# A change to a kernel

A Trainium2 kernel in Tile. Each change is traced through the code before it is run; then its result is given, and at the end why.

## The inputs

From the reference program:

~~~python
kernel_name = 'mk_sandwich_d2_jaxref_r8_4a3301'
~~~

The reference program's inputs, by name, type and shape:

~~~text
L0_attn_x: float32 [2, 1024, 128]
L0_attn_Wq: float32 [512, 128]
L0_attn_Wk: float32 [512, 128]
L0_attn_Wv: float32 [1024, 128]
L0_ffn_gate_w: float32 [8, 128]
L0_ffn_w1: float32 [8, 128, 128]
L0_ffn_b1: float32 [8, 128]
L0_ffn_w2: float32 [8, 128, 128]
L0_ffn_b2: float32 [8, 128]
L0_ffn_w3: float32 [8, 128, 128]
L0_ffn_b3: float32 [8, 128]
L0_ffn_sw1: float32 [256, 128]
L0_ffn_sw2: float32 [256, 128]
L0_ffn_sw3: float32 [128, 256]
L1_attn_Wq: float32 [128, 128]
L1_attn_bq: float32 [128]
L1_attn_Wk: float32 [128, 128]
L1_attn_bk: float32 [128]
L1_attn_Wv: float32 [128, 128]
L1_attn_bv: float32 [128]
L1_attn_Wo: float32 [128, 128]
L1_attn_bo: float32 [128]
L1_ffn_wqkv: float32 [2, 128, 1536]
L1_ffn_q_scale: float32 [2, 64]
L1_ffn_k_scale: float32 [2, 64]
L1_ffn_wo: float32 [2, 512, 128]
L1_ffn_ln_g: float32 [2, 128]
L1_ffn_ln_b: float32 [2, 128]
L1_ffn_w1: float32 [2, 128, 682]
L1_ffn_b1: float32 [2, 682]
L1_ffn_w2: float32 [2, 341, 128]
L1_ffn_b2: float32 [2, 128]
~~~

## The kernel

This version passes the check below. Parts that the changes do not touch are left out, as marked.

~~~python
from contextlib import ExitStack
from itertools import chain
import numpy as np
import concourse.bass as bass
import concourse.tile as tile
from concourse import mybir
from concourse._compat import with_exitstack
F32 = mybir.dt.float32
F32R = mybir.dt.float32r
F16 = mybir.dt.float16
BF16 = mybir.dt.bfloat16
I32 = mybir.dt.int32
AF = mybir.ActivationFunctionType
ALU = mybir.AluOpType
AX = mybir.AxisListType
PSUM = bass.MemoryType.PSUM
ENGINES = [getattr(mybir.EngineType, n) for n in ("PE", "DVE", "Activation", "Pool")]
B, N, D = 2, 1024, 128
NT = N // 128
EPS = 1e-5
NEG = -1e30
VSCALE = 256.0
OSCALE = 64.0
class Core:
    def __init__(self, tc, A):
        self.tc, self.nc, self.A = tc, tc.nc, A
    def pool(self, name, bufs, side, **kw):
        return self.tc.tile_pool(name=name, bufs=bufs, side=side, reuse_waits="tile", **kw)
    def psum(self, name, bufs):
        return self.tc.tile_pool(name=name, bufs=bufs, space=PSUM, reuse_waits="tile")
    def f(self, ap):
        return ap.bitcast(F32)
    def mm3(self, out, lh, ll, rh, rl, start=True, stop=True, **kw):
        mm = self.nc.tensor.matmul
        mm(out, lh, rh, start=start, stop=False, **kw)
        mm(out, lh, rl, start=False, stop=False, **kw)
        mm(out, ll, rh, start=False, stop=stop, **kw)
    def rsqrt(self, pool, x, n, low):
        nc = self.nc
        nc.vector.tensor_scalar(x, x, low, None, ALU.max)
        y = pool.tile([128, n], F32, name="rs_y")
        z = pool.tile([128, n], F32, name="rs_z")
        yi = y.bitcast(I32)
        nc.vector.tensor_scalar(yi, x.bitcast(I32), 1, None, ALU.arith_shift_right)
        nc.vector.tensor_scalar(yi, yi, -1.0, float(0x5F3759DF), ALU.mult, ALU.add)
        for _ in range(3):
# ... lines 47 to 49 left out
        return y
    def exp_tables(self, after=None):
        with ExitStack() as es:
            if after is not None:
                es.enter_context(self.tc.issue_after(after.ins))
            self.nc.scalar.preload_act_table_set("natural_log_exp_and_others")
    def ln_stats(self, pool, src, T=NT, newton=False):
        nc = self.nc
        st = pool.tile([128, T, 6], F32, name="ln_st")
        mv = pool.tile([128, T, 2], F32, name="ln_mv")
        for t in range(T):
            nc.vector.bn_stats(st[:, t, :], src(t))
            nc.vector.bn_aggr(mv[:, t, :], st[:, t, :])
        rs = pool.tile([128, T], F32, name="ln_rs")
        nc.vector.tensor_scalar(rs, mv[:, :, 1], EPS, None, ALU.add)
        if newton:
            return mv, self.rsqrt(pool, rs, T, EPS)
        rstd = pool.tile([128, T], F32, name="ln_rstd")
        nc.gpsimd.tensor_tensor(rstd, rs, self.nhalf[:, :T], ALU.pow)
        return mv, rstd
    def ln_apply(self, dst, src, mv, rstd, t):
        return self.nc.vector.tensor_scalar(dst, src, mv[:, t, 0:1], rstd[:, t : t + 1], ALU.subtract, ALU.mult)
    def ln_scalar(self, pool, xs, mv, rstd):
        nb = pool.tile([128, len(xs)], F32, name="ln_nb")
        self.nc.vector.scalar_tensor_tensor(nb, mv[:, :, 0], -1.0, rstd, ALU.mult, ALU.mult)
        for t, x in enumerate(xs):
            self.nc.scalar.activation(x, x, AF.Identity, scale=rstd[:, t : t + 1], bias=nb[:, t : t + 1])
    def ln_tokens(self, pool, src, name):
        mv, rstd = self.ln_stats(pool, lambda t: src[:, t, :])
        xn = pool.tile([128, NT, D], F32, name=name)
        for t in range(NT):
            self.ln_apply(xn[:, t, :], src[:, t, :], mv, rstd, t)
        return xn
    def ln_to(self, pool, dst, src, mv, rstd, scalar=False):
        if scalar:
            T = len(dst)
            nb = pool.tile([128, T], F32, name="ln_nb")
            self.nc.vector.scalar_tensor_tensor(nb, mv[:, :T, 0], -1.0, rstd[:, :T], ALU.mult, ALU.mult)
        for t, y in enumerate(dst):
            if scalar:
                self.nc.scalar.activation(y, src(t), AF.Identity, scale=rstd[:, t : t + 1], bias=nb[:, t : t + 1])
            else:
                self.ln_apply(y, src(t), mv, rstd, t)
    def add_ln(self, pool, X, src, T=NT, t0=0, y=None, scalar=False):
        nc = self.nc
        mv, rstd = self.ln_stats(pool, src, T)
        if y is None:
            y = pool.tile([128, T, D], F32, name="ln_y")
        self.ln_to(pool, [y[:, t, :] for t in range(T)], src, mv, rstd, scalar)
        nc.vector.tensor_tensor(X[:, t0 : t0 + T, :], X[:, t0 : t0 + T, :], y, ALU.add)
    def split_r(self, hi, lo, src):
        a = self.nc.scalar.copy(hi, src)
        return a, self.nc.vector.tensor_tensor(lo, src, self.f(hi) if hi.dtype == F32R else hi, ALU.subtract)
    def transposed(self, ps_pool, xn, c):
        ps = ps_pool.tile([128, 512], F32, name="sm")
        for i in range(4):
            self.nc.tensor.transpose(ps[:, 128 * i : 128 * i + 128], xn[:, 4 * c + i, :], self.ident)
        return ps
    def split_T(self, pool, ps_pool, xn, name):
        h = pool.tile([128, N], F32R, name=name + "h")
        l = pool.tile([128, N], F32R, name=name + "l")
        for c in range(2):
            ps = self.transposed(ps_pool, xn, c)
            s = slice(512 * c, 512 * c + 512)
            self.split_r(h[:, s], l[:, s], ps)
        return h, l
def phase1(k, X):
    nc, A = k.nc, k.A
    H, R = 8, 64
    QSCALE = 16.0
    MSCALE = 64.0
    with ExitStack() as es:
        pool = lambda name, bufs: es.enter_context(k.pool(name, bufs, "left"))
        wp = pool("p1w", 1)
        xp = pool("p1x", 1)
# ... lines 125 to 130 left out
        ps_sm = k.ps_sm
        big = lambda: ps_big.tile([128, 2, 512], F32, name="big")
        flat = lambda ps: ps.rearrange("p a n -> p (a n)")
        w = tp.tile([128, 2, 512], F32, name="w")
        nc.sync.dma_start(w, A["t_wqk"])
        wqh = tp.tile([128, 2, 512], F16, name="wqh")
        wql = tp.tile([128, 2, 512], F16, name="wql")
        wv = tp.tile([128, H, D], F32, name="wv")
        wvh = wp.tile([128, H, D], F16, name="wvh")
        wvl = wp.tile([128, H, D], F16, name="wvl")
        V = [[wp.tile([128, NT, 2, D + 1], F16, name=f"V{i}{n}") for n in "hl"] for i in range(2)]
        mz = [wp.tile([128, 4, 128], F16, name=f"mz{i}") for i in range(2)]
        ones = wp.tile([128, 128], F16, name="ones")
        def scaled(hi, lo, src, scale):
            a = nc.scalar.activation(hi, src, AF.Copy, scale=scale)
            return a, nc.vector.scalar_tensor_tensor(lo, src, scale, hi, ALU.mult, ALU.subtract)
        S = {}
        def tokens(b):
            xn = tp.tile([128, NT, D], F32, name="xn")
            xTh, xTl = x2.tile([128, N], F16, name="xTh"), x2.tile([128, N], F16, name="xTl")
            for c in range(2):
                src = X[:, NT * b + 4 * c : NT * b + 4 * c + 4, :]
                mv, rstd = k.ln_stats(x2, lambda t: src[:, t, :], 4, False)
                k.ln_to(x2, [xn[:, 4 * c + t, :] for t in range(4)], lambda t: src[:, t, :], mv, rstd, scalar=b == 1)
                s = slice(512 * c, 512 * c + 512)
                yield
                hi, _ = k.split_r(xTh[:, s], xTl[:, s], k.transposed(ps_sm, xn, c))
                S["first"] = S.get("first", hi)
            S["x", b] = xTh, xTl
        def project(pair, which):
            b, a = pair // 4, pair % 4
            xTh, xTl = S["x", b]
            ps = big()
            ws = slice(128 * a, 128 * a + 128)
            for c in range(2):
                s = slice(512 * c, 512 * c + 512)
                k.mm3(ps[:, c, :], wqh[:, which, ws], wql[:, which, ws], xTh[:, s], xTl[:, s])
            n = "qk"[which]
            hi, lo = qp.tile([128, N], F16, name=n + "h"), qp.tile([128, N], F16, name=n + "l")
            S[n, pair] = hi, lo
            scaled(hi, lo, flat(ps), QSCALE / VSCALE)
        def values_of(pair, c):
            b, a = pair // 4, pair % 4
            xTh, xTl = S["x", b]
            vh, vl = V[pair % 2]
            ps = big().rearrange("p a (t n) -> p (a t) n", t=2)
            hs = slice(2 * a, 2 * a + 2)
            for i in range(4):
                ts = slice(512 * c + 128 * i, 512 * c + 128 * i + 128)
                k.mm3(ps[:, i, :], xTh[:, ts], xTl[:, ts], wvh[:, hs, :], wvl[:, hs, :])
            src = ps.rearrange("p t (e d) -> p t e d", e=2)
            s = slice(4 * c, 4 * c + 4)
            k.split_r(vh[:, s, :, :D], vl[:, s, :, :D], src)
        rows = (slice(0, 64), slice(64, 128))
        def maxima(n):
            u, i = n // 8, n % 8
            pair, t, c = u // 2, 4 * (u % 2) + i // 2, i % 2
            qh, kh = S["q", pair][0], S["k", pair][0]
            ps = big()
            for e, r in enumerate(rows):
                nc.tensor.matmul(ps[:, e, :], qh[r, 128 * t : 128 * t + 128], kh[r, 512 * c : 512 * c + 512], start=True, stop=True)
            if i == 0:
                S["n", u] = up.tile([128, 4, 2, 2], F32, name="nm")
            S["red"] = nc.vector.tensor_reduce(S["n", u][:, i // 2, c, :], ps, AX.X, ALU.max, negate=True)
            if i == 7:
                negated(u)
        def negated(u):
            nm = S.pop(("n", u))
            nb = up.tile([128, 4, 2], F32, name="nb")
            nc.vector.tensor_tensor(nb, nm[:, :, 0, :], nm[:, :, 1, :], ALU.min)
            nc.vector.tensor_scalar(mz[u % 2][:, :, 0:128:64], nb, 1.0 / MSCALE, None, ALU.mult)
        def as_rows(u):
            z = mz[u % 2]
            ps = ps_sm.tile([128, 512], F32, name="sm")
            for i in range(4):
                nc.tensor.matmul(ps[:, 128 * i : 128 * i + 128], z[:, i, :], k.ident16, start=True, stop=True)
            S["m", u] = up.tile([128, 512], F16, name="mrow")
            nc.scalar.copy(S["m", u], ps)
        def scores(n):
# ... lines 210 to 212 left out
            ks, qs = slice(128 * j, 128 * j + 128), slice(512 * c, 512 * c + 512)
            st = big()
            for i, (l, r) in enumerate(((kh, qh), (kh, ql), (kl, qh), (ones, m))):
                for e, d in enumerate(rows):
# ... lines 217 to 219 left out
            p = pp.tile([128, 2, 512], F32, name="p", bufs=3)
            S["exp"] = nc.scalar.activation(p, st, AF.Exp, scale=QSCALE**-2)
            hl = pp.tile([128, 2, 2, 512], F16, name="hl", bufs=18)
# ... lines 223 to 225 left out
        def values(n):
            u, i = n // 8, n % 8
            pair, c, e = u // 2, u % 2, i % 2
            t = 4 * c + i // 2
            vh, vl = V[pair % 2]
            S["u", n] = po = ps_u.tile([128, D + 1], F32, name="pu") if n % 2 else ps_sm.tile([128, D + 1], F32, name="sm")
            ts = slice(128 * (t % 4), 128 * (t % 4) + 128)
            for j in range(NT):
                hl = S["p", 8 * u + j]
                k.mm3(po, hl[:, 0, e, ts], hl[:, 1, e, ts], vh[:, j, e, :], vl[:, j, e, :], start=j == 0, stop=j == NT - 1)
        def accumulate(n):
            u, i = n // 8, n % 8
            pair, c, e = u // 2, u % 2, i % 2
            b, h, t = pair // 4, 2 * (pair % 4) + e, 4 * c + i // 2
            po = S.pop(("u", n))
            ri = up.tile([128, 1], F32, name="ri")
            nc.vector.reciprocal(ri, po[:, D : D + 1])
            acc = k.acc
            if h == 0:
                nc.vector.tensor_scalar(acc[:, t, :], po[:, :D], ri, None, ALU.mult)
            else:
                nc.vector.scalar_tensor_tensor(acc[:, t, :], po[:, :D], ri, acc[:, t, :], ALU.mult, ALU.add)
            if h == H - 1 and i == 7:
                finish = lambda pool: k.add_ln(pool, X, lambda t: acc[:, 4 * c + t, :], 4, NT * b + 4 * c, scalar=True)
                if b == 0:
                    S["finish"] = finish
                else:
                    k.later.append(finish)
        steps = B * H // 2 * 16
        nc.gpsimd.memset(ones, MSCALE)
        for i in range(2):
            nc.gpsimd.memset(mz[i], 0.0)
            nc.gpsimd.memset(V[i][0][:, :, :, D : D + 1], VSCALE)
            nc.gpsimd.memset(V[i][1][:, :, :, D : D + 1], 0.0)
        for _ in tokens(0):
            pass
        scaled(wqh, wql, w, VSCALE)
        with k.tc.issue_after(S["first"].ins):
            nc.scalar.dma_start(wv, A["t_wv"])
            k.rest(nc.scalar)
        yield "main"
        ps_big = es.enter_context(k.psum("p1b", 3))
        ps_u = es.enter_context(k.psum("p1u", 1))
        for i in range(2):
            project(0, i)
        done = 0
        ahead = 12
        lag = 9
        last = {}
        def queue(f, *args):
            traced = nc.cur_bb.bb.instructions
            start = len(traced)
            with ExitStack() as after:
                for i in last.values():
                    after.enter_context(k.tc.issue_after(i))
                f(*args)
            for i in traced[start:]:
                if i.engine in ENGINES:
                    last[i.engine] = i
        def behind(f, *args):
            with ExitStack() as after:
                for i in last.values():
                    after.enter_context(k.tc.issue_after(i))
                f(*args)
        for m in range(steps + lag + 1):
            if m == 0:
                while done < 8:
                    queue(maxima, done)
                    done += 1
                queue(as_rows, 0)
                behind(scaled, wvh, wvl, wv, VSCALE)
            if m < steps:
                queue(scores, m)
            if m == 30:
                more = tokens(1)
            if m in (30, 36, 42):
                behind(next, more, None)
            if m == 100:
                projecting.close()
            while done < min(steps, m + 1 + ahead):
                queue(maxima, done)
                done += 1
            if 0 <= m - lag - 1 < steps:
                queue(accumulate, m - lag - 1)
                if "finish" in S:
                    behind(S.pop("finish"), xp)
            if 0 <= m - lag < steps:
                queue(values, m - lag)
            if m % 8 == 4 and m + 4 < steps:
                queue(as_rows, m // 8 + 1)
            if m % 16 in (1, 3) and m // 16 + 1 < B * H // 2:
                queue(project, m // 16 + 1, m % 16 // 2)
            if m in (2, 4):
                queue(values_of, 0, m // 2 - 1)
            if m % 16 in (13, 15) and m // 16 + 1 < B * H // 2:
                queue(values_of, m // 16 + 1, m % 16 // 2 - 6)
            if m in (72, 80, 88) or m >= 101 and m % 2 == 0:
                behind(k.tick)
def np_halves(w):
    v = w.rearrange("p t d -> p (t d)")
    return [v[:, 512 * i : 512 * i + 512].rearrange("p (t d) -> p t d", d=64) for i in range(2)]
def phase2(k, X):
    nc, A = k.nc, k.A
    E = 8
    with ExitStack() as es:
        pool = lambda name, bufs: es.enter_context(k.pool(name, bufs, "right"))
        sp = pool("p2s", 1)
        gp = pool("p2g", 1)
        dp = es.enter_context(k.tc.tile_pool(name="p2d", bufs=2, space=bass.MemoryType.DRAM))
        ps_sm = k.ps_sm
        big = lambda: ps_big.tile([128, 2, 512], F32, name="big")
        flat = lambda ps: ps.rearrange("p a n -> p (a n)")
        work = lambda: gp.tile([128, NT, 128], F32, name="work")
        gb = sp.tile([128, 4 * E], F32, name="gb")
# ... lines 340 to 343 left out
        W = {}
        def load(pool, n, m, raw, split=nc.vector):
            w = raw[:, :m, :]
            nc.sync.dma_start(w, A["t_" + n])
            h, l = pool.tile([128, m, D], F32R, name=n + "h"), pool.tile([128, m, D], F32R, name=n + "l")
            nc.scalar.copy(h, w)
            split.tensor_tensor(l, w, k.f(h), ALU.subtract)
            W[n] = h, l
        S = {}
        def tokens(b, xp):
            Xb = X[:, NT * b : NT * b + NT, :]
            mv, rstd = k.ln_stats(gp, lambda t: Xb[:, t, :])
            yield
            xn = work()
            xT = xp.tile([128, N], F32, name="xT")
            xTh = xp.tile([128, N], F32R, name="xTh")
            xTl = xp.tile([128, N], F32R, name="xTl")
            S[b] = xT, xTh, xTl
            for c in range(2):
                for t in range(4 * c, 4 * c + 4):
                    k.ln_apply(xn[:, t, :], Xb[:, t, :], mv, rstd, t)
                yield
                s = slice(512 * c, 512 * c + 512)
                ps = k.transposed(ps_sm, xn, c)
                nc.scalar.copy(xT[:, s], ps)
                k.split_r(xTh[:, s], xTl[:, s], xT[:, s])
                yield
        def gates(b, xp):
            xT = S[b][0]
            ps = ps_sm.tile([128, NT, E], F32, name="sm")
            for t in range(NT):
                nc.tensor.matmul(ps[:, t, :], xT[:, 128 * t : 128 * t + 128], gwT, start=True, stop=True)
            m = gp.tile([128, NT], F32, name="m")
            nc.vector.tensor_reduce(m, ps, AX.X, ALU.max)
            bc = lambda ap: ap.unsqueeze(2).to_broadcast([128, NT, E])
            lg = gp.tile([128, NT, E], F32, name="lg")
            nc.vector.tensor_tensor(lg, ps, bc(m), ALU.subtract)
            ex = gp.tile([128, NT, E], F32, name="ex")
            nc.scalar.activation(ex, lg, AF.Exp)
            yield
            nc.vector.tensor_reduce(m, ex, AX.X, ALU.add)
            ri = gp.tile([128, NT], F32, name="ri")
            nc.vector.reciprocal(ri, m)
            sc = gp.tile([128, NT, E], F32, name="sc")
            nc.vector.tensor_tensor(sc, ex, bc(ri), ALU.mult)
            cmp, c2 = (work_.rearrange("p t (i e) -> p t i e", e=E) for work_ in np_halves(work()))
            mine = sc.unsqueeze(3).to_broadcast([128, NT, E, E])
            other = sc.unsqueeze(2).to_broadcast([128, NT, E, E])
            nc.vector.tensor_tensor(cmp, other, mine, ALU.is_gt)
            nc.vector.tensor_tensor(c2, other, mine, ALU.is_equal)
            yield
            nc.vector.tensor_tensor(c2, c2, k.tri.unsqueeze(1).to_broadcast([128, NT, E, E]), ALU.mult)
            nc.vector.tensor_tensor(cmp, cmp, c2, ALU.add)
            rank = gp.tile([128, NT, E], F32, name="rank")
            nc.vector.tensor_reduce(rank, cmp, AX.X, ALU.add)
            rows = work()
            nc.gpsimd.memset(rows, 0.0)
            for o in (0, 32):
                nc.vector.tensor_scalar(rows[:, :, o : o + E], rank, 1.5, None, ALU.is_lt)
            nc.vector.tensor_tensor(rows[:, :, 64 : 64 + E], sc, rows[:, :, 0:E], ALU.mult)
            yield
            rT = xp.tile([128, N], F32R, name="rT")
            sT = gp.tile([128, N], F32, name="sT")
            for c in range(2):
                s = slice(512 * c, 512 * c + 512)
                ps = k.transposed(ps_sm, rows, c)
                nc.scalar.copy(rT[0:64, s], ps[0:64, :])
                nc.scalar.copy(sT[64 : 64 + E, s], ps[64 : 64 + E, :])
                yield
            sd = dp.tile([E, N], F32, name="sd")
            nc.sync.dma_start(sd, sT[64 : 64 + E, :])
            S[b] += rT, sd
        b3n = sp.tile([128, D], F32, name="b3n")
        b3r = sp.tile([128, D], F32R, name="b3r")
        b3s = sp.tile([128, E, D], F32R, name="b3s")
        def biases():
            nc.gpsimd.memset(b3n, 0.0)
            nc.sync.dma_start(b3n[0:E, :], A["L0_ffn_b3"])
            nc.sync.dma_start(b3n[32 : 32 + E, :], A["L0_ffn_b3"])
            nc.vector.tensor_copy(b3r, b3n)
            nc.vector.tensor_tensor(b3r[32:64, :], b3n[32:64, :], k.f(b3r[32:64, :]), ALU.subtract)
            bc = lambda ap, d: ap.unsqueeze(d).to_broadcast([128, E, D])
            nc.vector.tensor_tensor(b3s, bc(k.f(b3r), 1), bc(k.bsel, 2), ALU.mult)
        for n in ("sw", "w1", "w3"):
            load(sp, n, 6 if n == "sw" else E, work(), nc.gpsimd)
# ... lines 429 to 431 left out
        yield
        yield from tokens(0, x0)
        yield from gates(0, x0)
        yield "main"
        ps_big = es.enter_context(k.psum("p2b", 3))
        xp = pool("p2z", 2)
        vp = pool("p2v", 2)
        op = pool("p2o", 2)
        wp = pool("p2w", 1)
        x1 = pool("p2y", 1)
        def outs(b):
            S[b] += (xp.tile([128, N], F32, name="yT"),)
        wl = lambda n, i: (W[n][0][:, i, :], W[n][1][:, i, :])
        def product(ps, w, hi, lo, start=True):
            for c in range(2):
                s = slice(512 * c, 512 * c + 512)
                k.mm3(ps[:, c, :], *w, hi[:, s], lo[:, s], start=start)
        def tile_of(name, dt=F32, **kw):
            return vp.tile([128, N], dt, name=name, **kw)
        def fetch(b, e):
            if e >= 0:
                sb = tile_of("sb")
                S["dma"] = nc.sync.dma_start(sb, S[b][4][e, :].partition_broadcast(128))
                S["s", b, e] = sb
        def stage_a(b, e):
            xT, xTh, xTl = S[b][:3]
            if e < 0:
                S["x", b, e] = xTh, xTl
                return
            xs = tile_of("xs")
            nc.vector.tensor_tensor(xs, xT, S.pop(("s", b, e)), ALU.mult)
            xh, xl = tile_of("xh", F32R, bufs=3), tile_of("xl", F32R, bufs=3)
            nc.scalar.copy(xh, xs)
            S["xl"] = nc.gpsimd.tensor_tensor(xl, xs, k.f(xh), ALU.subtract)
            S["x", b, e] = xh, xl
# ... lines 467 to 491 left out
        def stage_c(b, e):
# ... lines 493 to 502 left out
            y = op.tile([128, N], F32, name="y")
            nc.vector.scalar_tensor_tensor(y, flat(p2), b2(e), x3, ALU.add, ALU.mult)
            (nc.gpsimd if e % 2 else nc.vector).tensor_tensor(yT, yT, y, ALU.add)
        def finish(b):
            yT = S[b][5]
            for c in range(2):
                ps = ps_sm.tile([128, 4, 128], F32, name="sm")
                for i in range(4):
                    t = 4 * c + i
                    nc.tensor.transpose(ps[:, i, :], yT[:, 128 * t : 128 * t + 128], k.ident)
                k.add_ln(xp, X, lambda t: ps[:, t, :], 4, NT * b + 4 * c)
        units = [(b, e) for b in range(B) for e in range(-2, E)]
        n = len(units)
        ahead = chain(tokens(1, x1), gates(1, x1))
        for i in range(-2, n + 3):
            if i == -2:
                load(wp, "w2", E, work(), nc.gpsimd)
# ... lines 520 to 529 left out
            if i == 2:
                for f in k.later:
                    f(xp)
                k.later.clear()
            if i >= 2:
                next(ahead, 0)
                next(ahead, 0)
            for b in range(B):
# ... lines 538 to 542 left out
def phase3(k, X):
    nc, A = k.nc, k.A
    G, HD = 4, 8
    with ExitStack() as es:
        pool = lambda name, bufs: es.enter_context(k.pool(name, bufs, "left"))
        cp = pool("p3c", 1)
        xp = pool("p3x", 1)
        ps_sm = k.ps_sm
        work = lambda: xp.tile([128, NT, D], F32, name="work")
        causal = cp.tile([128, 2, 128], BF16, name="causal")
        nc.gpsimd.dma_start(causal, A["c_causal"])
        identb = cp.tile([128, 128], BF16, name="identb")
        nc.vector.tensor_copy(identb, k.ident)
        pick = cp.tile([128, 4], F32, name="pick")
        nc.sync.dma_start(pick, A["c_pick3"])
        bias = cp.tile([96, 2, G], F32, name="bias")
# ... lines 559 to 561 left out
        bvo = cp.tile([128, 2, D], F32, name="bvo")
# ... lines 563 to 565 left out
        for i, n in enumerate("qk"):
            w = work().rearrange("p t d -> p (t d)")[:, : G * 96].rearrange("p (g m) -> p g m", g=G)
            nc.sync.dma_start(w, A["t_wqk3"][:, i])
            h = cp.tile([128, G, 96], F32R, name=n + "wh")
            l = cp.tile([128, G, 96], F32R, name=n + "wl")
# ... lines 571 to 576 left out
        for n in "vo":
            w = work()[:, 0, :]
            nc.sync.dma_start(w, A["L1_attn_W" + n])
            h = cp.tile([128, D], F32R, name=f"w{n}h")
            l = cp.tile([128, D], F32R, name=f"w{n}l")
# ... lines 582 to 584 left out
        S = {}
        def tokens(b):
            Xb = X[:, NT * b : NT * b + NT, :]
            mv, rstd = k.ln_stats(xp, lambda t: Xb[:, t, :])
            yield
            xn = work()
            xTh = xp.tile([128, N], F32R, name="xTh")
            xTl = xp.tile([128, N], F32R, name="xTl")
            S["x", b] = xTh, xTl
            for c in range(2):
                for t in range(4 * c, 4 * c + 4):
                    k.ln_apply(xn[:, t, :], Xb[:, t, :], mv, rstd, t)
                yield
                ps = k.transposed(ps_sm, xn, c)
                s = slice(512 * c, 512 * c + 512)
                k.split_r(xTh[:, s], xTl[:, s], ps)
                yield
        yield from tokens(0)
        yield "main"
        wp = pool("p3w", 1)
# ... lines 605 to 612 left out
        def bank():
            turn[0] += 1
            other = turn[0] * 3 % 6 < 3 and not turn[1]
            return pz.tile([128, 512], F32, name="bankz") if other else pb.tile([128, 512], F32, name="bank")
        of = (vp, wp)
        V = [of[i].tile([128, NT, 16, HD + 1], F32, name=f"V{i}") for i in range(2)]
        V16 = [of[i].tile([128, NT, 16, 32], F16, name=f"W{i}") for i in range(2)]
        mx = wp.tile([128, G, NT, 32], F16, name="mx")
        nc.sync.dma_start(mx, A["c_mx3"])
        mx2 = wp.tile([128, 2, 4, 4], F16, name="mx2")
        ao = [k.acc, wp.tile([128, NT, D], F32, name="ao")]
# ... lines 624 to 627 left out
        def values_of(b):
            xTh, xTl = S["x", b]
            for c in range(2):
                ps = ps_sm.tile([128, 4, D], F32, name="sm")
# ... lines 632 to 641 left out
        def make(u, n):
# ... lines 643 to 646 left out
            stk = qp.tile([128, N], F16, name=n + "st", bufs=3 if n == "q" else 1)
# ... lines 648 to 656 left out
            if n == "k":
                kz = qp.tile([128, 4, N], F16, name="kz")
# ... lines 659 to 687 left out
        def max_rows(u, c):
            if c:
                m = mx[:, u % G, 4:8, :].rearrange("p t (a r) -> p t a r", r=8)[:, :, :, 6]
                nc.vector.tensor_tensor(m, m, mx2[:, u % 2, :, :], ALU.min)
            ps = bank()
            for t in range(4 * c, 4 * c + 4):
                s = slice(128 * (t % 4), 128 * (t % 4) + 128)
                nc.tensor.matmul(ps[96:128, s], mx[:, u % G, t, :], k.ident16, start=True, stop=True, tile_position=(0, 96))
            nc.scalar.copy(S["q", u][96:128, 512 * c : 512 * c + 512], ps[96:128, :])
        order = [(0, j) for j in range(4)] + [(1, j) for j in range(8)]
        def scores(n):
# ... lines 699 to 704 left out
            pt = pp.tile([128, 4, 512], F32, name="pt")
# ... lines 706 to 714 left out
            if n % 2 == 0:
                hl = pp.tile([128, 2, 4, 512], F16, name="hl", bufs=2)
# ... lines 717 to 719 left out
        def values(n):
            u = n // 12
            b, g = u // G, u % G
            c, j = order[n % 12]
            if j == 0:
                S["o"] = ps_u.tile([128, 512], F32, name="pu")
            po = S["o"]
            pt, hl, s, w = S.pop(("p", n))
            parts = [(V[b], lambda a: pt[:, a, :w])]
            if hl is not None:
                parts = [(V16[b], lambda a, i=i: hl[:, i, a, :w]) for i in (1, 0)]
            for i, (v, of_head) in enumerate(parts):
                for a in reversed(range(4)):
                    nc.tensor.matmul(
                        po[32 * a : 32 * a + v.shape[3], s - 512 * c : 512],
                        v[:, j, 4 * g + a, :],
                        of_head(a),
                        start=j == 0 and i == 0,
                        stop=j == 4 * c + 3 and i == len(parts) - 1,
                        tile_position=(0, 32 * a),
                    )
            if j == 4 * c + 3:
                ot = op.tile([128, 512], F32, name="ot")
                nc.scalar.copy(ot, po)
                S["ot", n] = ot
        def outputs(n):
# ... lines 746 to 750 left out
            ps = ps_sm.tile([128, 4, 4, 32], F32, name="sm")
            for i in range(4):
                nc.tensor.transpose(ps[:, i, :, :], ot[:, 128 * i : 128 * i + 128], k.ident)
            ri = op.tile([128, 4, 4], F32, name="ri")
# ... lines 755 to 757 left out
            low = op.tile([128, 4, 4, HD], F32, name="low")
# ... lines 759 to 763 left out
        def finish(b, c):
            oh = op.tile([128, 512], F32R, name="oh", bufs=1)
            ol = op.tile([128, 512], F32R, name="ol", bufs=1)
            k.split_r(oh, ol, k.transposed(ps_sm, ao[b], c))
            ps = ps_sm.tile([128, 4, D], F32, name="sm")
            for i in range(4):
                ts = slice(128 * i, 128 * i + 128)
                k.mm3(ps[:, i, :], oh[:, ts], ol[:, ts], *wvo["o"])
            y = op.tile([128, 4, D], F32, name="y")
            nc.vector.tensor_tensor(y, ps, bvo[:, 1, :].unsqueeze(1).to_broadcast([128, 4, D]), ALU.add)
            k.add_ln(op, X, lambda t: y[:, t, :], 4, NT * b + 4 * c, y=y)
# ... lines 775 to 781 left out
        done = 0
        later = chain(tokens(1), values_of(1))
# ... lines 784 to 807 left out
def phase4(k, X):
    nc, A = k.nc, k.A
    H, HD, HID = 8, 64, 341
    with ExitStack() as es:
        pool = lambda name, bufs: es.enter_context(k.pool(name, bufs, "right"))
        cp = pool("p4c", 1)
        ps_sm = k.ps_sm
        mask = cp.tile([128, 2, 128], BF16, name="mask")
        nc.gpsimd.dma_start(mask, A["c_mask"])
        mask0 = cp.tile([128, 2, 128], BF16, name="mask0")
        nc.gpsimd.dma_start(mask0, A["c_mask0"])
        identb = cp.tile([128, 128], BF16, name="identb")
        nc.gpsimd.tensor_copy(identb, k.ident)
        pick = cp.tile([128, H, 128], F16, name="pick")
        nc.gpsimd.tensor_copy(pick, k.ident16[:, :H].unsqueeze(2).to_broadcast([128, H, 128]))
        fac = cp.tile([128, NT], F32, name="fac")
        nc.sync.dma_start(fac, A["c_fac"])
        kept = es.enter_context(k.tc.tile_pool(name="p4d", bufs=1, space=bass.MemoryType.DRAM)).tile([128, B * NT, D], F32, name="kept")
        F = [X[:, NT * b : NT * b + NT, :] for b in range(B)]
        def normalize(b):
            nc.sync.dma_start(kept[:, NT * b : NT * b + NT, :], F[b])
            mv, rstd = k.ln_stats(cp, lambda t: F[b][:, t, :])
            yield
            for t in range(NT):
                k.ln_apply(F[b][:, t, :], F[b][:, t, :], mv, rstd, t)
                if t == 3:
                    yield
        W = {}
        def weights(l, own, work):
            def split(pool, name, shape, dt, src, **kw):
                w = work(shape)
                nc.sync.dma_start(w, src)
                if dt == F16:
                    nc.gpsimd.tensor_scalar(w, w, OSCALE, None, ALU.mult)
                h, lo = pool.tile(shape, dt, name=name + "h"), pool.tile(shape, dt, name=name + "l")
                nc.scalar.copy(h, w)
                nc.gpsimd.tensor_tensor(lo, w, k.f(h) if dt == F32R else h, ALU.subtract)
                return h, lo
# ... lines 846 to 849 left out
            qs = own.tile([128, 2, 2, HD], F32, name="qs")
            nc.sync.dma_start(qs, A["t_qks"][l].partition_broadcast(128))
            tab = cp.tile([128, 4, NT, HD], F32, name="tab")
# ... lines 853 to 861 left out
            col = own.tile([128, 9], F32, name="col")
            nc.sync.dma_start(col, A["t_col4"][l])
            W[l] = *wq, *wo, *w1, *w2, col, tab, *wv
        S = {}
        xc = [cp.tile([1, 64], F32, name=f"xc{b}") for b in range(B)]
        def shifted(dst, src, t0, T, before):
            nc.sync.dma_start(dst[:, :, 0:64], src[:, t0 : t0 + T, 0:64])
            nc.sync.dma_start(dst[1:128, :, 64:128], src[0:127, t0 : t0 + T, 64:128])
            nc.sync.dma_start(dst[0:1, 1:T, 64:128], src[127:128, t0 : t0 + T - 1, 64:128])
            if t0 == 0:
                nc.gpsimd.memset(dst[0:1, 0, 64:128], 0.0)
            else:
                nc.sync.dma_start(dst[0:1, 0, 64:128], before)
        def stage_w(l, b, c):
            hx = cp.tile([128, 4, D], F32, name="hx", bufs=1)
            shifted(hx, F[b], 4 * c, 4, xc[b])
            if c == 0:
                nc.sync.dma_start(xc[b], F[b][127:128, 3, 64:128])
            S["hx", l, b, c] = hx
        def stage_x(l, b, c):
            hTh = cp.tile([128, 512], F32R, name="hTh", bufs=2)
            hTl = cp.tile([128, 512], F32R, name="hTl", bufs=2)
            k.split_r(hTh, hTl, k.transposed(ps_sm, S.pop(("hx", l, b, c)), 0))
            S["h", l, b, c] = hTh, hTl
        def work0(shape):
            t = k.acc.rearrange("p t d -> p (t d)")
            n = int(np.prod(shape[1:]))
            return t[:, :n] if len(shape) == 2 else t[:, :n].rearrange("p (a d) -> p a d", d=D)
# ... lines 890 to 894 left out
        for _ in normalize(1):
# ... lines 896 to 898 left out
        wp = pool("p4w", 1)
        sp = pool("p4s", 2)
        ps = [es.enter_context(k.psum(f"p4{n}", b)) for n, b in zip("xyz", (3, 3, 1))]
        turn = [6]
        def bank(kind=None):
            turn[0] = (turn[0] + 1) % 7
            return ps[turn[0] // 3].tile([128, 512], F32, name="b1")
        class FromBank:
            tile = staticmethod(lambda shape, dt, name: bank())
        def from_bank(shape, dt):
            t = bank()
            if dt == F16:
                t = t.bitcast(F16)
            return t[:, :shape[1]]
        from_sm = lambda shape, dt: ps_sm.tile(shape, dt, name="sm")
        SRC = {'c2': 1, 'f': 0, 'g': 1, 'x': 0}
# ... lines 915 to 918 left out
        QB = 3
        RV = 6
        RK = 5
        K = [wp.tile([128, H, 192], F16, name=f"K{i}") for i in range(RK)]
        V = [wp.tile([128, H, HD + 1], F32, name=f"V{i}") for i in range(RV)]
        Vs = [wp.tile([128, H, HD + 1], F32, name=f"Vs{i}") for i in range(RV)]
        xm = [wp.tile([1, 64], F32, name=f"xm{b}") for b in range(B)]
        Kc = [wp.tile([128, H, 64], F16, name=f"Kc{b}") for b in range(B)]
        Vc = [wp.tile([64, H, HD + 1], F32, name=f"Vc{b}") for b in range(B)]
        Z = [wp.tile([128, 4, 256], F16, name=f"Z{i}") for i in range(2)]
        mz = [wp.tile([128, 128], F16, name=f"mz{i}") for i in range(2)]
# ... lines 930 to 934 left out
        ENG = {'kc': 'a', 'qh': 'a', 'kh': 'a', 'z': 'a', 'oh': 'd', 'ql': 'd', 'kl': 'p', 'ul': 'd', 'gl': 'd', 'ol': 'p', 'qn': 'p', 'kn': 'p', 'uh': 'a', 'gh': 'd', 'fl': 'd', 'v': 'a', 'ra': 'p', 'rb': 'p', 'lnh': 'a', 'lno': 'd', 'mt': 'a'}
        EDGE = {'ol': 'p', 'qh': 'a'}
        SPAN = (0, 30)
        engine = lambda n, i: ENG[n] if SPAN[0] <= i < SPAN[1] else EDGE.get(n, ENG[n])
        eng = lambda n, i=8: {"a": nc.scalar, "d": nc.vector, "p": nc.gpsimd}[engine(n, i)]
        def cpy(n, dst, src, i=8):
            (nc.scalar.copy if engine(n, i) == "a" else eng(n, i).tensor_copy)(dst, src)
# ... lines 942 to 949 left out
        def stage_a(i):
# ... lines 951 to 954 left out
            rot = ep.tile([128, 2, H, HD], F32, name="rot")
            t2 = ep.tile([128, 2, H, HD], F32, name="t2")
# ... lines 957 to 969 left out
        def stage_a1(i):
# ... lines 971 to 973 left out
            ss = ep.tile([128, 2 * H], F32, name="ss")
            nc.vector.tensor_reduce(ss, sq.rearrange("p j h d -> p (j h) d"), AX.X, ALU.add)
            nc.vector.tensor_scalar(ss, ss, 1e-24, None, ALU.max)
            y = ep.tile([128, 2 * H], F32, name="rn")
            z = ep.tile([128, 2 * H], F32, name="rz")
# ... lines 979 to 984 left out
        def stage_b0(i):
# ... lines 986 to 992 left out
            q16 = ep.tile([128, 4, 256], F16, name="q16")
            k16 = ep.tile([128, 4, 256], F16, name="k16")
# ... lines 995 to 999 left out
        def stage_b1(i):
# ... lines 1001 to 1010 left out
            Q = sp.tile([128, H, 128], F16, name="Q", bufs=QB)
            Qz = sp.tile([128, H, 128], F16, name="Qz", bufs=QB)
# ... lines 1013 to 1060 left out
        def stage_c2(i):
            ps = src_c2([128, 128], F16)
            nc.tensor.transpose(ps, S.pop(("z", i)), k.ident16)
            mT = sp.tile([128, 128], F16, name="mT")
            cpy("mt", mT, ps, i)
            S["m", i] = mT
        def stage_d(i):
# ... lines 1068 to 1071 left out
            p = sp.tile([128, H, 2, 64], F32, name="p")
# ... lines 1073 to 1085 left out
        def stage_e(i):
            v0 = i % RV
            p = S.pop(("p", i))
            o = sp.tile([128, H, HD], F32, name="u")
            for g in range(2):
# ... lines 1091 to 1101 left out
                ri = sp.tile([128, 4], F32, name="ri")
# ... lines 1103 to 1105 left out
        def stage_e1(i):
            o = S.pop(("o", i))
            o16 = sp.tile([128, 2, 512], F16, name="o16")
            of = o.rearrange("p h d -> p (h d)")
            cpy("oh", o16[:, 0, :], of, i)
            eng("ol", i).tensor_tensor(o16[:, 1, :], of, o16[:, 0, :], ALU.subtract)
            oT = sp.tile([128, 2, 4, 128], F16, name="oT")
            nc.sync.dma_start_transpose(oT.rearrange("p e a n -> p (e a) n"), o16.rearrange("p e n -> p (e n)"))
            S["t", i] = oT
        def stage_f(i):
            l, b, t = where(i)
            woh, wol = W[l][2:4]
            oT = S.pop(("t", i))
            ps = src_f([128, D], F32)
            for a in range(4):
                k.mm3(ps, oT[:, 0, a, :], oT[:, 1, a, :], woh[:, a, :], wol[:, a, :], start=a == 0, stop=a == 3)
            nc.vector.scalar_tensor_tensor(F[b][:, t, :], ps, 1.0 / OSCALE, F[b][:, t, :], ALU.mult, ALU.add)
        def stage_g(l, b, t0, T, last):
# ... lines 1124 to 1128 left out
            def place(name, other):
                if last:
                    t = sq_place if other == "sq" else ep.tile([128, 2, H, HD], F32, name=other)
                    return t.rearrange("p j h d -> p (j h d)")[:, :512]
                return sp.tile([128, 512], F32, name=name, bufs=1)
# ... lines 1134 to 1152 left out
            gh = sp.tile([128, 512], F32R, name="gh", bufs=1)[:, :n]
            gl = sp.tile([128, 512], F32R, name="gl", bufs=1)[:, :n]
# ... lines 1155 to 1158 left out
            for i in range(3):
                pg = bank("g")[:, :n]
                k.mm3(pg, w1h[:, 3 + i, :], w1l[:, 3 + i, :], gh, gl)
                ge = sp.tile([128, 512], F32, name="ge", bufs=3)[:, :n]
# ... lines 1163 to 1165 left out
            for i, u in enumerate(ges):
# ... lines 1167 to 1169 left out
                uh = sp.tile([128, 512], F32R, name="uh", bufs=2)[:, :n]
                ul = sp.tile([128, 512], F32R, name="ul", bufs=2)[:, :n]
# ... lines 1172 to 1199 left out
        ENDS = [3, 7, 11, 15, 19, 23, 27, 29, 31]
        LAST = 23
        PRI = (0, 0, 0, 0, 0, 0, 0, 0, 0, 0, 0, 0)
        late = (0, 0, 2, 2, 2, 3, 4, 5, 5, 5, 6)
        gens = []
        def advance():
            with k.tc.high_priority(offset=PRI[11]):
                gens[:] = [g for g in gens if next(g, 0) is None]
        i = 0
        while i < 32 + late[-1] or gens:
            if i == 2:
                own = es.enter_context(k.pool("p4v", 1, "right"))
            if i == 12:
                gens.append(weights(1, own, lambda shape: ep.tile(shape, F32, name="t2")))
            ORDER = (2, 4, 7, 8, 0, 1, 10, -1, -1, 6, 9, 5, 3)
# ... lines 1215 to 1227 left out
            if 0 <= n < 32:
                l, b, t = where(n)
                if n in ENDS:
                    T = n - ([-1] + ENDS)[ENDS.index(n)]
# ... lines 1232 to 1234 left out
def tile_kernel(ctx: ExitStack, tc: tile.TileContext, A, out, first=1, last=4):
    nc = tc.nc
    k = Core(tc, A)
    const = ctx.enter_context(tc.tile_pool(name="const", bufs=1))
    X = const.tile([128, B * NT, D], F32, name="X")
    tokens = lambda t: A["L0_attn_x"].rearrange("b (t p) d -> p (b t) d", p=128)[:, t, :]
# ... lines 1241 to 1243 left out
    k.ident = const.tile([128, 128], F32, name="ident")
    nc.sync.dma_start(k.ident, A["c_ident"])
    k.ident16 = const.tile([128, 128], F16, name="ident16")
    nc.vector.tensor_copy(k.ident16, k.ident)
    k.nhalf = const.tile([128, 16], F32, name="nhalf")
    nc.vector.memset(k.nhalf, -0.5)
    k.zero = const.tile([128, 1], F32, name="zero")
    nc.gpsimd.memset(k.zero, 0.0)
    k.one = const.tile([128, 1], F32, name="one")
    nc.gpsimd.memset(k.one, 1.0)
    k.tri = const.tile([128, 8, 8], F32, name="tri")
    k.bsel = const.tile([128, 8], F32, name="bsel")
    k.acc = const.tile([128, NT, D], F32, name="acc")
    k.ps_sm = ctx.enter_context(tc.tile_pool(name="ps_sm", bufs=1, space=PSUM))
    def rest(eng):
        t = slice(NT, B * NT)
        eng.dma_start(X[:, t, :], tokens(t))
        eng.dma_start(k.tri, A["c_tri"])
        eng.dma_start(k.bsel, A["c_bsel"])
# ... lines 1263 to 1267 left out
    k.later = []
    gens = [f(k, X) for f in (phase1, phase2, phase3, phase4)[first - 1 : last]]
    ready = [False] * len(gens)
    def prepare(i):
        if i < len(gens) and not ready[i]:
            ready[i] = next(gens[i]) == "main"
    for i, g in enumerate(gens):
        while not ready[i]:
            prepare(i)
        def tick(*after):
            with ExitStack() as es:
                for ins in after:
                    es.enter_context(tc.issue_after(ins.ins))
                prepare(i + 1)
        k.tick = tick
        for _ in g:
# ... lines 1284 to 1373 left out
def kernel(**inputs):
# ... lines 1375 to 1378 left out
    for name, a in {**inputs, **layouts(inputs), **consts()}.items():
        a = np.ascontiguousarray(a)
        arrays["in_" + name] = a
        aps[name] = nc.dram_tensor("in_" + name, a.shape, mybir.dt.from_np(a.dtype), kind="ExternalInput").ap()
    out = nc.dram_tensor("out_0", (B, N, D), F32, kind="ExternalOutput").ap()
# ... lines 1384 to 1388 left out
~~~

## The check

Each version is built for the chip and then run in the instruction-level simulator with its race detector on. The run must end, and the outputs must be finite and agree with the reference within bounds. A version can fail by a data race, a semaphore race, a deadlock, NaN or inf, wrong values, a read of memory that it has not written, or a refusal by the build. The simulator fills memory that was never written with NaN and refuses most reads of bytes that still belong to an earlier tile. Tile gives a tile its slot at its first write; tiles of one tag take their slots in the order in which the code first writes them, while other ready work may be reordered; a deadlock over slots is found when the kernel is built.

## Change 1, to the kernel above

~~~diff
--- before.py
+++ after.py
@@ -24,6 +24,7 @@
 class Core:
     def __init__(self, tc, A):
         self.tc, self.nc, self.A = tc, tc.nc, A
+        self.last = {}
     def pool(self, name, bufs, side, **kw):
         return self.tc.tile_pool(name=name, bufs=bufs, side=side, reuse_waits="tile", **kw)
     def psum(self, name, bufs):
@@ -90,6 +91,26 @@
                 self.nc.scalar.activation(y, src(t), AF.Identity, scale=rstd[:, t : t + 1], bias=nb[:, t : t + 1])
             else:
                 self.ln_apply(y, src(t), mv, rstd, t)
+    def behind(self, f, *args):
+        with ExitStack() as after:
+            for i in self.last.values():
+                after.enter_context(self.tc.issue_after(i))
+            return f(*args)
+    def queue(self, f, *args):
+        traced = self.nc.cur_bb.bb.instructions
+        start = len(traced)
+        r = self.behind(f, *args)
+        for i in traced[start:]:
+            if i.engine in ENGINES:
+                self.last[i.engine] = i
+        return r
+    def add_ln_steps(self, pool, X, src, T, t0):
+        mv, rstd = self.ln_stats(pool, src, T)
+        yield
+        y = pool.tile([128, T, D], F32, name="ln_y")
+        self.ln_to(pool, [y[:, t, :] for t in range(T)], src, mv, rstd, True)
+        yield
+        self.nc.vector.tensor_tensor(X[:, t0 : t0 + T, :], X[:, t0 : t0 + T, :], y, ALU.add)
     def add_ln(self, pool, X, src, T=NT, t0=0, y=None, scalar=False):
         nc = self.nc
         mv, rstd = self.ln_stats(pool, src, T)
@@ -151,6 +172,7 @@
             for c in range(2):
                 src = X[:, NT * b + 4 * c : NT * b + 4 * c + 4, :]
                 mv, rstd = k.ln_stats(x2, lambda t: src[:, t, :], 4, False)
+                yield
                 k.ln_to(x2, [xn[:, 4 * c + t, :] for t in range(4)], lambda t: src[:, t, :], mv, rstd, scalar=b == 1)
                 s = slice(512 * c, 512 * c + 512)
                 yield
@@ -201,7 +223,7 @@
             nc.vector.tensor_scalar(mz[u % 2][:, :, 0:128:64], nb, 1.0 / MSCALE, None, ALU.mult)
         def as_rows(u):
             z = mz[u % 2]
-            ps = ps_sm.tile([128, 512], F32, name="sm")
+            ps = flat(big())[:, :512]
             for i in range(4):
                 nc.tensor.matmul(ps[:, 128 * i : 128 * i + 128], z[:, i, :], k.ident16, start=True, stop=True)
             S["m", u] = up.tile([128, 512], F16, name="mrow")
@@ -246,11 +268,11 @@
             else:
                 nc.vector.scalar_tensor_tensor(acc[:, t, :], po[:, :D], ri, acc[:, t, :], ALU.mult, ALU.add)
             if h == H - 1 and i == 7:
-                finish = lambda pool: k.add_ln(pool, X, lambda t: acc[:, 4 * c + t, :], 4, NT * b + 4 * c, scalar=True)
-                if b == 0:
-                    S["finish"] = finish
+                args = X, lambda t: acc[:, 4 * c + t, :], 4, NT * b + 4 * c
+                if b == 0 or c == 0:
+                    S["finish"] = k.add_ln_steps(xp, *args)
                 else:
-                    k.later.append(finish)
+                    k.later.append(lambda pool: k.add_ln(pool, *args, scalar=True))
         steps = B * H // 2 * 16
         nc.gpsimd.memset(ones, MSCALE)
         for i in range(2):
@@ -271,56 +293,40 @@
         done = 0
         ahead = 12
         lag = 9
-        last = {}
-        def queue(f, *args):
-            traced = nc.cur_bb.bb.instructions
-            start = len(traced)
-            with ExitStack() as after:
-                for i in last.values():
-                    after.enter_context(k.tc.issue_after(i))
-                f(*args)
-            for i in traced[start:]:
-                if i.engine in ENGINES:
-                    last[i.engine] = i
-        def behind(f, *args):
-            with ExitStack() as after:
-                for i in last.values():
-                    after.enter_context(k.tc.issue_after(i))
-                f(*args)
         for m in range(steps + lag + 1):
             if m == 0:
                 while done < 8:
-                    queue(maxima, done)
+                    k.queue(maxima, done)
                     done += 1
-                queue(as_rows, 0)
-                behind(scaled, wvh, wvl, wv, VSCALE)
+                k.queue(as_rows, 0)
+                k.behind(scaled, wvh, wvl, wv, VSCALE)
             if m < steps:
-                queue(scores, m)
-            if m == 30:
+                k.queue(scores, m)
+            if m == 22:
                 more = tokens(1)
-            if m in (30, 36, 42):
-                behind(next, more, None)
+            if m in (22, 26, 30, 36, 42):
+                k.queue(next, more, None)
             if m == 100:
                 projecting.close()
             while done < min(steps, m + 1 + ahead):
-                queue(maxima, done)
+                k.queue(maxima, done)
                 done += 1
             if 0 <= m - lag - 1 < steps:
-                queue(accumulate, m - lag - 1)
-                if "finish" in S:
-                    behind(S.pop("finish"), xp)
+                k.queue(accumulate, m - lag - 1)
+            if "finish" in S and m % 2:
+                k.queue(next, S["finish"], None)
             if 0 <= m - lag < steps:
-                queue(values, m - lag)
+                k.queue(values, m - lag)
             if m % 8 == 4 and m + 4 < steps:
-                queue(as_rows, m // 8 + 1)
+                k.queue(as_rows, m // 8 + 1)
             if m % 16 in (1, 3) and m // 16 + 1 < B * H // 2:
-                queue(project, m // 16 + 1, m % 16 // 2)
+                k.queue(project, m // 16 + 1, m % 16 // 2)
             if m in (2, 4):
-                queue(values_of, 0, m // 2 - 1)
+                k.queue(values_of, 0, m // 2 - 1)
             if m % 16 in (13, 15) and m // 16 + 1 < B * H // 2:
-                queue(values_of, m // 16 + 1, m % 16 // 2 - 6)
-            if m in (72, 80, 88) or m >= 101 and m % 2 == 0:
-                behind(k.tick)
+                k.queue(values_of, m // 16 + 1, m % 16 // 2 - 6)
+            if m in (72, 76, 80, 84, 88, 92) or m >= 101 and m % 2 == 0:
+                k.queue(k.tick)
 def np_halves(w):
     v = w.rearrange("p t d -> p (t d)")
     return [v[:, 512 * i : 512 * i + 512].rearrange("p (t d) -> p t d", d=64) for i in range(2)]
@@ -345,6 +351,7 @@
         def load(pool, n, m, raw, split=nc.vector):
             w = raw[:, :m, :]
             nc.sync.dma_start(w, A["t_" + n])
+            yield
             h, l = pool.tile([128, m, D], F32R, name=n + "h"), pool.tile([128, m, D], F32R, name=n + "l")
             nc.scalar.copy(h, w)
             split.tensor_tensor(l, w, k.f(h), ALU.subtract)
@@ -359,10 +366,9 @@
             xTh = xp.tile([128, N], F32R, name="xTh")
             xTl = xp.tile([128, N], F32R, name="xTl")
             S[b] = xT, xTh, xTl
+            k.ln_to(gp, [xn[:, t, :] for t in range(NT)], lambda t: Xb[:, t, :], mv, rstd, scalar=True)
+            yield
             for c in range(2):
-                for t in range(4 * c, 4 * c + 4):
-                    k.ln_apply(xn[:, t, :], Xb[:, t, :], mv, rstd, t)
-                yield
                 s = slice(512 * c, 512 * c + 512)
                 ps = k.transposed(ps_sm, xn, c)
                 nc.scalar.copy(xT[:, s], ps)
@@ -425,7 +431,7 @@
             bc = lambda ap, d: ap.unsqueeze(d).to_broadcast([128, E, D])
             nc.vector.tensor_tensor(b3s, bc(k.f(b3r), 1), bc(k.bsel, 2), ALU.mult)
         for n in ("sw", "w1", "w3"):
-            load(sp, n, 6 if n == "sw" else E, work(), nc.gpsimd)
+            yield from load(sp, n, 6 if n == "sw" else E, work(), nc.gpsimd)
             yield
         biases()
         x0 = pool("p2x", 1)
@@ -516,7 +522,8 @@
         ahead = chain(tokens(1, x1), gates(1, x1))
         for i in range(-2, n + 3):
             if i == -2:
-                load(wp, "w2", E, work(), nc.gpsimd)
+                for _ in load(wp, "w2", E, work(), nc.gpsimd):
+                    pass
             if 0 <= i < n:
                 if units[i][1] == -2:
                     outs(units[i][0])
~~~

### Trace

1. Hunks, in order.
- `Core.__init__`: a Python dict `self.last`.
- `Core.behind`, `Core.queue`: moved out of `phase1`, now returning a value. `add_ln_steps` is a generator form of `add_ln`, with `ln_y` from the given pool.
- phase1 `tokens`: one more `yield` after `ln_stats`.
- `as_rows`: its PSUM tile moves from tag `sm` (`ps_sm`, bufs=1) to tag `big` (`ps_big`, bufs=3).
- `accumulate`: finishing work for (b=0) and (b=1, c=0) becomes a stepped generator in `S["finish"]`.
- Main loop: `queue`/`behind` become `k.` methods; `next(more)` runs at m = 22, 26, 30, 36, 42 through `k.queue` instead of `behind`; `finish` and `tick` also go through `k.queue`, with extra tick turns.
- phase2: `load` becomes a generator; `tokens` uses ScalarE `ln_to` over all eight slices.

2. `as_rows` on `big`. Shape: `flat(big())` is [128,1024]; `[:, :512]` is 2 KiB per partition, the first bank of the pair, and each matmul writes 128 columns within it. The ScalarE copy reads those same 512 columns. PSUM total is unchanged: `p1b` 3 × 2 banks, `p1u` 1, `ps_sm` 1, eight in all. Does the extra `big` tile upset slot order? Its matmuls are queued on PE in code order like the other `big` users inside the loop, and its reader is the ScalarE copy in the same call. Nothing later in the code has to run for that slot to free, so it closes.

3. `tokens(1)` trips. Call 1 (m=22): tiles, then `ln_stats` for c=0. Call 2 (m=26): `ln_to` for c=0 on ScalarE. Call 3 (m=30): `k.split_r(..., k.transposed(ps_sm, xn, 0))`, then `ln_stats` for c=1. Call 4 (m=36): `ln_to`. Call 5 (m=42): second `transposed` and split, then `S["x", 1]` is set. Five calls exhaust it, and `for _ in tokens(0)` takes the extra yield without harm. So PSUM tag `sm` is first wanted at m=30.

4. Who holds `sm` at m=30? `values(n)` takes `ps_u` "if n % 2 else" `ps_sm`, so even n uses `sm`. With `lag = 9`, m=29 queues `values(20)`, an even n, whose accumulating matmuls write the single `sm` slot. Its readers are in `accumulate(20)`: `nc.vector.reciprocal(ri, po[:, D : D + 1])` and the `acc` update. That call comes when m-10 = 20, so m=30. Within trip m=30 the order in the code is: `scores(30)`, `next(more)`, `maxima`, `accumulate(20)`, then `values(21)` on `pu`. The transposes of `more` are therefore coded after `values(20)` has taken the slot and before `accumulate(20)` gives it up.

5. Did that placement hang before? At m=30 the earlier code called `behind(next, more, None)`, which gives the new instructions edges to `last` but does not update `last`. Later `maxima` and `accumulate` then had no edge onto the waiting transposes and could be issued ahead of them. (In that version call 1 at m=30 held only the LayerNorm; the transposes came at m=36 and 42, likewise even trips.) The property that kept it live is that `last` was untouched.

6. With `k.queue`, after call 3, `for i in traced[start:]: if i.engine in ENGINES: self.last[i.engine] = i` runs. Then `last[PE]` is the fourth transpose into `sm`. `last[DVE]` is the `tensor_scalar(rs, ...)` of the c=1 statistics; that instruction does not itself depend on the transposes, since `behind` draws edges only to earlier `last` entries, not between instructions of one call. So is `accumulate(20)` still free to run first? The next statement decides.

7. `while done < min(steps, m + 1 + ahead)`: at m=29 the bound is 42, so indices 0..41 are done; at m=30 the bound is 43 and steps is 128, so `k.queue(maxima, 42)` runs once. Its matmuls are on PE and get an edge behind `last[PE]`, the fourth transpose. Its `nc.vector.tensor_reduce(...)` reads those matmuls' PSUM, so it needs them. 42 % 8 = 2, so `negated` is not called, and `last[DVE]` becomes this reduce.

8. `k.queue(accumulate, 20)` follows, and its DVE instructions get an edge behind that reduce. The chain for the `sm` slot is:
- transposes of `more` need the slot held by `values(20)`;
- that slot is released only after `reciprocal` and the `acc` update of `accumulate(20)`;
- those are ordered after `tensor_reduce` of `maxima(42)`;
- which needs the matmuls of `maxima(42)`;
- which are ordered after the fourth transpose of `more`.
This is a closed cycle. Could the transposes go before `values(20)` instead? They carry an edge behind `last[PE]`, which at that point is a queued instruction after `values(20)`, and tiles of tag `sm` are first written in code order. Could another slot serve? `ps_sm` is opened with `bufs=1`. No schedule escapes. The omitted lines of `scores` only add PE, ACT and other work before `more`; they cannot release `sm`.

9. m=42 repeats it: `values(32)` is queued at m=41 into `sm`, `more` transposes next, then `maxima(54)`, then `accumulate(32)`.

10. Remaining places. `k.queue(k.tick)` runs at even m after `accumulate` of the even n, and an even m queues an odd-n `values` into `pu`, so `sm` is free there; a tick's own use of `sm` has its readers in the same step where printed. `add_ln_steps` touches no `sm`: it reads `acc`, writes `ln_y`, and its three steps run on odd trips in order. Exhausted generators return None through `next(..., None)`, adding nothing.

11. phase2 `load` as a generator: `yield from` at the three printed calls and a draining `for` for `w2` run the split before `W[n]` is used. The DMA into `w` precedes both readers in Tile's tracked order. phase2 `tokens` writes all of `xn` through `ln_to` before either `transposed`; `nb` is a fresh tile written before its reads. ScalarE reading and writing SBUF with [128,1] scale and bias is an ordinary activation per the Trainium skill's ScalarE page.

12. Weighing: step 8 gives a cycle among issue-order edges and a one-slot PSUM tag, independent of timing, and it is met while the build schedules, before any run. No race, value fault or refusal was found in the printed lines to precede it. The forecast is a deadlock over the `sm` slot at m=30.

Verdict before the run: it deadlocks (chance of passing: 3 in 100).

### Result

The version deadlocked.

~~~text
DeadlockException: Deadlock detected!
Tile work_4260 (needed by I-4261, InstDMACopy from kernel.py::353) is waiting for a slot of tag 'work' (without tag= or offset=, a tile's tag is its name) of pool 'p2g' (bufs=1); all of that tag's slots are held by work_3823.
Tile sm_1594 (needed by I-1595, InstMatmult from kernel.py::127) is waiting for a slot of tag 'sm' (without tag= or offset=, a tile's tag is its name) of pool 'ps_sm' (bufs=1); all of that tag's slots are held by sm_1540.
If the tiles on a line above must be live at the same time, raise bufs= for their tag or give some of them another tag.
  line 1391, in kernel: with tile.TileContext(nc, schedule_with_timeline_sim=True) as tc:
~~~

## Trying a fix

Steps 4 to 9 found it: `sm_1594` is a transpose of `more`, and `sm_1540`, likely `values(20)`, holds the one slot; `work_4260` waits downstream. Calls 3 and 5 must be queued where `sm` is already released: odd trips 31 and 43, one literal, keeping every queue edge.

~~~diff
--- before.py
+++ after.py
@@ -305,5 +305,5 @@
             if m == 22:
                 more = tokens(1)
-            if m in (22, 26, 30, 36, 42):
+            if m in (22, 26, 31, 36, 43):
                 k.queue(next, more, None)
             if m == 100:
~~~

At m=31 and m=43 the last holders of `sm`, `values(20)` and `values(32)`, have had their `accumulate` queued one trip earlier, and the next even `values` is coded after the transposes and their readers. All slot waits then point backwards. `S["x", 1]` is set at m=43, before `project(4, 0)` at m=49. The remaining risk is the left-out `bufs` of `x2`, as batch 0's `xTh` is read until m=47, and a second fault among the queued ticks. Chance of passing: 85 in 100.

The patched version passed the check.

The pass confirms that with calls 3 and 5 of `more` one trip later the build finds an order, the `work` wait included; the patched version was not run on a chip. The patch cures the fault and keeps the `queue` edges, at the price of one trip's delay for two calls. "All slot waits" was more than the printed lines show. Queueing `more` after `accumulate` would be another place.

## Why change 1 failed

A one-slot tag stays live only if the readers that free the slot can be issued before the tile that waits for it. This comes from the code: the edges that `queue` draws from `last`, and `bufs=1` of `ps_sm`. Before the change the calls of `more` went through `behind`, which left `last` alone, so `maxima` and `accumulate` were not chained to the waiting transposes.

On a chip. The build stops while the instructions are being ordered, so no program exists and nothing reaches a chip.

The trace in hindsight. Step 8 decided it, resting on step 4 (who holds `sm`), step 6 (`last[PE]`) and step 7 (`maxima(42)` between the transposes and `accumulate(20)`).

Step 9's second cycle, at m=42, was not run against alone, since the build stops at the first; the patched version removes it by the same shift of one trip. The trace did not foresee the message's `work` line. It is gone in the patched version, which leaves phase2's `load` as it was, so it was a consequence of the stuck chain.

To carry over. When work that waits for a slot of a tag whose slots are all held (here the one slot of `ps_sm`) goes from a call that leaves the per-engine "last" records alone to one that updates them, check whether the reader freeing the slot is coded later and is now chained, even through another engine, behind the waiting instruction.
